# Reordering of the first pipeline steps: second node quad, hidden-layer matmuls, filter values and messages

A Trainium2 kernel in Tile, reviewed for correctness before it was run.

## The reference

~~~python
import numpy as np
import jax
import jax.numpy as jnp
def _softmax(x, axis=-1):
    return jax.nn.softmax(x, axis=axis)
def _gelu(x):
    return jax.nn.gelu(x, approximate=True)
def _silu(x):
    return jax.nn.silu(x)
def _sigmoid(x):
    return jax.nn.sigmoid(x)
def _layernorm(x, axis=-1, eps=1e-05):
    m = jnp.mean(x, axis=axis, keepdims=True)
    v = jnp.var(x, axis=axis, keepdims=True)
    return (x - m) / jnp.sqrt(v + eps)
def _scatter_add(tgt, idx, src, axis=0):
    return tgt.at[idx].add(src)
def _segment_sum(src, seg, n):
    return jax.ops.segment_sum(src, seg, n)
kernel_name = 'mk_gnn_preln_d1_gnn_r8_e6f850'
def setup_inputs(seed: int=0):
    np.random.seed(seed)
    _w = jnp.asarray
    def _rec_inputs():
        import jax
        import jax.numpy as jnp
        _gk = jax.random.key(seed)
        x = -0.000202 + 1 * jax.random.normal(jax.random.fold_in(_gk, 1), (12500, 128), jnp.float32)
        _s = jax.random.randint(jax.random.fold_in(_gk, 2), (200000,), 0, 12500, jnp.int32)
        _d = jax.random.randint(jax.random.fold_in(_gk, 3), (200000,), 0, 12500, jnp.int32)
        _loop = jnp.arange(12500, dtype=jnp.int32)
        src = jnp.concatenate([_s, _d, _loop])
        dst = jnp.concatenate([_d, _s, _loop])
        _o = jnp.argsort(dst, stable=True)
        src = src[_o]
        dst = dst[_o]
        edge_attr_20 = -8.62073e-06 + 0.999901 * jax.random.normal(jax.random.fold_in(_gk, 12), (412500, 20), jnp.float32)
        edge_weight = jax.random.uniform(jax.random.fold_in(_gk, 13), (412500,), jnp.float32, 0.0, 0.999999)
        return (x, src, dst, edge_attr_20, edge_weight)
    x, src, dst, edge_attr_20, edge_weight = _rec_inputs()
    def _L0_gnn_setup():
        import jax, jax.numpy as jnp
        import numpy as np
        N_ATOMS = 6250
        N_EDGES = 200000
        N_ATOM_BASIS = 128
        N_RBF = 20
        N_FILTERS = 128
        LOG2 = 0.6931471805599453
        def ssp(x):
            return jax.nn.softplus(x) - LOG2
        key = jax.random.key(seed)
        ks = jax.random.split(key, 16)
        x = jax.random.normal(ks[0], (N_ATOMS, N_ATOM_BASIS), dtype=jnp.float32)
        f_ij = jax.random.normal(ks[1], (N_EDGES, N_RBF), dtype=jnp.float32)
        rcut_ij = jax.random.uniform(ks[2], (N_EDGES,), dtype=jnp.float32)
        idx_i = jnp.sort(jax.random.randint(ks[3], (N_EDGES,), 0, N_ATOMS))
        idx_j = jax.random.randint(ks[4], (N_EDGES,), 0, N_ATOMS)
        s = lambda fi: 1.0 / np.sqrt(fi)
        W_in2f = jax.random.normal(ks[5], (N_ATOM_BASIS, N_FILTERS), dtype=jnp.float32) * s(N_ATOM_BASIS)
        W_f1 = jax.random.normal(ks[6], (N_RBF, N_FILTERS), dtype=jnp.float32) * s(N_RBF)
        b_f1 = jnp.zeros((N_FILTERS,), dtype=jnp.float32)
        W_f2 = jax.random.normal(ks[7], (N_FILTERS, N_FILTERS), dtype=jnp.float32) * s(N_FILTERS)
        b_f2 = jnp.zeros((N_FILTERS,), dtype=jnp.float32)
        W_o1 = jax.random.normal(ks[8], (N_FILTERS, N_ATOM_BASIS), dtype=jnp.float32) * s(N_FILTERS)
        b_o1 = jnp.zeros((N_ATOM_BASIS,), dtype=jnp.float32)
        W_o2 = jax.random.normal(ks[9], (N_ATOM_BASIS, N_ATOM_BASIS), dtype=jnp.float32) * s(N_ATOM_BASIS)
        b_o2 = jnp.zeros((N_ATOM_BASIS,), dtype=jnp.float32)
        return {'x': x, 'f_ij': f_ij, 'rcut_ij': rcut_ij, 'idx_i': idx_i, 'idx_j': idx_j, 'W_in2f': W_in2f, 'W_f1': W_f1, 'b_f1': b_f1, 'W_f2': W_f2, 'b_f2': b_f2, 'W_o1': W_o1, 'b_o1': b_o1, 'W_o2': W_o2, 'b_o2': b_o2}
    _L0_gnn_all = _L0_gnn_setup()
    _L0_gnn_in = {k: v for k, v in _L0_gnn_all.items() if k in ('W_in2f', 'W_f1', 'b_f1', 'W_f2', 'b_f2', 'W_o1', 'b_o1', 'W_o2', 'b_o2')}
    del _L0_gnn_all
    return {'x': x, 'src': src, 'dst': dst, 'edge_attr_20': edge_attr_20, 'edge_weight': edge_weight, 'L0_gnn_W_in2f': _L0_gnn_in['W_in2f'], 'L0_gnn_W_f1': _L0_gnn_in['W_f1'], 'L0_gnn_b_f1': _L0_gnn_in['b_f1'], 'L0_gnn_W_f2': _L0_gnn_in['W_f2'], 'L0_gnn_b_f2': _L0_gnn_in['b_f2'], 'L0_gnn_W_o1': _L0_gnn_in['W_o1'], 'L0_gnn_b_o1': _L0_gnn_in['b_o1'], 'L0_gnn_W_o2': _L0_gnn_in['W_o2'], 'L0_gnn_b_o2': _L0_gnn_in['b_o2']}
def reference(x, src, dst, edge_attr_20, edge_weight, L0_gnn_W_in2f, L0_gnn_W_f1, L0_gnn_b_f1, L0_gnn_W_f2, L0_gnn_b_f2, L0_gnn_W_o1, L0_gnn_b_o1, L0_gnn_W_o2, L0_gnn_b_o2):
    import jax
    import jax.numpy as jnp
    def _L0_gnn_ref(x, f_ij, rcut_ij, idx_i, idx_j, W_in2f, W_f1, b_f1, W_f2, b_f2, W_o1, b_o1, W_o2, b_o2):
        import jax, jax.numpy as jnp
        import numpy as np
        N_ATOMS = 6250
        N_EDGES = 200000
        N_ATOM_BASIS = 128
        N_RBF = 20
        N_FILTERS = 128
        LOG2 = 0.6931471805599453
        def ssp(x):
            return jax.nn.softplus(x) - LOG2
        h = x @ W_in2f
        Wij = ssp(f_ij @ W_f1 + b_f1) @ W_f2 + b_f2
        Wij = Wij * rcut_ij[:, None]
        x_ij = h[idx_j] * Wij
        agg = jax.ops.segment_sum(x_ij, idx_i, num_segments=h.shape[0])
        out = ssp(agg @ W_o1 + b_o1) @ W_o2 + b_o2
        return out
    h = jnp.maximum(_layernorm(x, axis=-1), 0.0)
    x = x + _L0_gnn_ref(h, edge_attr_20, edge_weight, src, dst, L0_gnn_W_in2f, L0_gnn_W_f1, L0_gnn_b_f1, L0_gnn_W_f2, L0_gnn_b_f2, L0_gnn_W_o1, L0_gnn_b_o1, L0_gnn_W_o2, L0_gnn_b_o2)
    return x
~~~

## The kernel before

This version passed the check below.

Parts that the change does not touch are left out, as marked.

~~~python
from contextlib import ExitStack
import concourse.bass as bass
import concourse.tile as tile
from concourse import mybir
from concourse.ap import dram_disjoint_views
from concourse.masks import make_identity
from concourse._compat import with_exitstack
F32 = mybir.dt.float32
BF16 = mybir.dt.bfloat16
F16 = mybir.dt.float16
I32 = mybir.dt.int32
AF = mybir.ActivationFunctionType
ALU = mybir.AluOpType
PSUM = bass.MemoryType.PSUM
P = 128
TG = 16
CH = 512
NCHUNK = TG * P // CH
QT = CH // P
SEGS = (88, 44, 30, 14, 14, 8, 4)
XK = 300
RW = P + 1
VIEWS = 16
BG = 8
ZR = 8
ZN = 1
WR = 42
PK = 2
HOLD = 16
BACK = 16
UT = 6
BIG = float(1 << 11)
EPS = 1e-5
FIRST = 64
NEAR = 2 * P
# ... lines 36 to 58 left out
):
    nc = tc.nc
    N, D = x.shape
    NG = f_t.shape[0]
    RBF = w_f1.shape[0]
    NT = NG * TG
    assert D == P and src_t.shape == (P, NT)
    NTILE = ceil_div(N, P)
    SUMT = ceil_div(N + P, P)
    parts = next(n for n in range(3, SUMT + 1) if SUMT % n == 0)
    const = ctx.enter_context(tc.tile_pool(name="const", bufs=1))
    NBLK = NTILE
    NFLAG = 6 * len(SEGS) + 9
    QB = QT * NBLK
    assert sum(SEGS) == NG
    NCH = ceil_div(n_edges, CH)
    class Segment:
        def __init__(self, k):
# ... lines 77 to 91 left out
            self.clears = []
            self.cleared = self.c0 + (self.c1 - self.c0) // 2 if k == 0 else self.c0
        def tiles(self, b):
            return self.T + (self.b0 <= b < self.b1)
        def row(self, b):
            return (b * self.T + min(max(b - self.b0, 0), self.b1 - self.b0)) * P
    def sbuf(name, shape, dtype=F32):
        return const.tile(shape, dtype, name=name)
    def spread(t, n):
        return t[:, None, :].to_broadcast([t.shape[0], n, P])
    QN = QT * P
    NQ = ceil_div(N, QN)
    NC = NG * NCHUNK
    NPART = ceil_div(NC, P)
    WP = 3 * WR
# ... lines 107 to 111 left out
    for c in range(NC):
        n = c // PK * PK * CH * N // n_edges
        table_of.append(0 if n < QN - NEAR - P else min(n // QN, NQ - 1) + 1)
    ident = sbuf("ident", [P, P])
    eps = sbuf("eps", [P, 1])
# ... lines 117 to 139 left out
    ln = ctx.enter_context(tc.tile_pool(name="ln", bufs=2))
    state = ctx.enter_context(tc.tile_pool(name="state", bufs=1))
    early_room = state.tile([P, NTILE * P], F32, name="early_room", tag="agg")
# ... lines 143 to 149 left out
    NP = NC // PK
# ... lines 151 to 156 left out
    def load_x(q):
        n = min(QT, NTILE - q * QT)
        full = min(n, N // P - q * QT)
        xb = ln.tile([P, QT, P], F32, name="xb")
# ... lines 161 to 171 left out
    def bounds(i, engine):
        h = heads[i]
        c0 = h.start
        while c0 < h.stop:
            t = table_of[c0 * PK]
            c1 = next((c for c in range(c0, h.stop) if table_of[c * PK] != t), h.stop)
            engine.memset(base[:, c0:c1], float(tables[t][0]))
            engine.memset(last_w[:, c0:c1], float(tables[t][1] - WR))
# ... lines 180 to 195 left out
    def relative(k):
        n = parts_c[k][1]
        d0 = ln.tile([P, 1], F32, name="d0")
# ... lines 199 to 203 left out
    def ranges(psum):
        ends = ln.tile([P, 2, NPART], F32, name="ends", bufs=1)
# ... lines 206 to 214 left out
        worst = ln.tile([P, 1], F32, name="worst_rel", bufs=1)
        nc.vector.tensor_reduce(worst, ends, axis=mybir.AxisListType.XY, op=ALU.max)
        nbad = psum.tile([P, QT, P], F32, name="nbad", tag="acc")[:1, 0, :1]
        nc.tensor.matmul(nbad, worst, ones, start=True, stop=True)
        nc.vector.tensor_copy(bad[:, NFLAG - 3:NFLAG - 2], nbad)
    def constants():
# ... lines 221 to 252 left out
        for t in range(QT):
            nc.vector.memset(turn[:, :, t:t + 1], -1.0 if t % 2 else 1.0)
        nc.vector.tensor_scalar(prow_i, prow_i, 7, None, op0=ALU.logical_shift_right)
        nc.vector.tensor_copy(prow, prow_i)
        nc.vector.scalar_tensor_tensor(after, ident, BIG, after, op0=ALU.mult, op1=ALU.add)
        nc.vector.tensor_scalar(rest_of, after, -1.0, 1.0, op0=ALU.mult, op1=ALU.add)
    def biases(psum):
        nc.vector.tensor_scalar(nbf1, bf1, -1.0, None, op0=ALU.mult)
        b12 = psum.tile([P, QT, P], F32, name="b12", tag="acc")[:, 0, :]
# ... lines 262 to 268 left out
    def late_biases(psum):
        nc.vector.tensor_scalar(nbo1, bo1, -1.0, None, op0=ALU.mult)
        b12 = psum.tile([P, QT, P], F32, name="b12_out", tag="acc")[:, 0, :]
# ... lines 272 to 275 left out
    def make_h(q, psum):
        n = min(QT, NTILE - q * QT)
        xb = early.pop(q, None)
        if xb is None:
            xb = load_x(q)
            for _ in range(3):
                yield
        st = ln.tile([P, QT, 6], F32, name="st")
        mv = ln.tile([P, QT, 2], F32, name="mv")
# ... lines 285 to 287 left out
        rs = ln.tile([P, QT], F32, name="rs")
# ... lines 289 to 291 left out
        ve = ln.tile([P, QT], F32, name="ve")
        nc.vector.tensor_scalar(ve[:, :n], mv[:, :n, 1], EPS, -0.5, op0=ALU.add, op1=ALU.mult)
        r2 = ln.tile([P, QT], F32, name="r2")
# ... lines 295 to 302 left out
        xps = psum.tile([P, QT, P], F32, name="xps", tag="acc")
        for i in range(n):
            nc.tensor.transpose(xps[:, i, :], xb[:, i, :], ident)
        xT = ln.tile([P, QT, P], F32, name="xT")
        nc.scalar.activation(xT[:, :n, :], xps[:, :n, :], AF.Relu)
        yield
        hps = psum.tile([P, QT, P], F32, name="hps", tag="acc")
        for i in range(n):
            nc.tensor.matmul(hps[:, i, :], xT[:, i, :], win, start=True, stop=True)
        hb = ln.tile([P, QT, 3, P], BF16, name="hb")
# ... lines 313 to 345 left out
    def x_pieces(t0, n):
        n0 = t0 * P
        full = min(n, N // P - t0)
        rest = N - n0 - full * P if full < n else 0
        pieces = []
        if full:
# ... lines 352 to 362 left out
    def finish(t0, n, sT, quad, psum, z, xo=None, bank=("v", 3)):
        pieces = x_pieces(t0, n)
        if xo is None:
            xo = quad.tile([P, QT, P], F32, name="xo", bufs=6)
# ... lines 367 to 370 left out
        a_n = quad.tile([P, 2, CH], F32, name="a_out", tag="a", bufs=2)[:, 0, :n * P]
        r_n = quad.tile([P, 2, CH], F32, name="r_out", tag="r", bufs=3)[:, 0, :n * P]
# ... lines 373 to 377 left out
        v = psum.tile([P, QT, P], F32, name="v_out", tag=bank[0], bufs=bank[1])
# ... lines 379 to 387 left out
    def anyway(edge, quad, psum):
        none = edge.tile([P, SUMT // parts * P], F32, name="none", bufs=1)
# ... lines 390 to 393 left out
        with tc.For_i(0, NG, 1) as g:
            f = edge.tile([P, CH], F32, name="f")
# ... lines 396 to 399 left out
            for name, t in (("src", src_t), ("dst", dst_t)):
                e = edge.tile([P, TG], I32, name=name)
                nc.sync.dma_start(e, t[:, bass.ds(g * TG, TG)])
                ends.append(e)
            rcut = edge.tile([P, TG], F32, name="rcut")
            nc.sync.dma_start(rcut, rcut_t[:, bass.ds(g * TG, TG)])
            src = edge.tile([P, TG], F32, name="src_f")
            nc.vector.tensor_copy(src, ends[0])
            a = edge.tile([P, NCHUNK, CH], F32, name="a")
            r = edge.tile([P, NCHUNK, CH], F32, name="r")
            for c in range(NCHUNK):
                z = psum.tile([P, 2, CH], F32, name="z")[:, 0, :]
# ... lines 412 to 415 left out
            count = edge.tile([P, TG], F32, name="count")
            other = edge.tile([P, TG], F32, name="other")
            row = edge.tile([P, TG], I32, name="row")
            for t in range(TG):
                c, i = divmod(t, QT)
                nodes = psum.tile([P, P], F32, name="nodes")
                nc.tensor.transpose(nodes, src[:, t:t + 1].to_broadcast([P, P]), ident)
                same = quad.tile([P, P], F32, name="same")
                nc.vector.tensor_scalar(same, nodes, src[:, t:t + 1], rcut[:, t:t + 1],
                                        op0=ALU.is_equal, op1=ALU.mult)
                mark = quad.tile([P, P], F32, name="mark")
# ... lines 427 to 435 left out
                near = quad.tile([P, 3, P], BF16, name="near")
# ... lines 437 to 439 left out
                v = psum.tile([P, P], F32, name="v", bufs=3)
                nc.tensor.matmul(v, r[:, c, i * P:(i + 1) * P], wf2, start=True, stop=True)
                hg = quad.tile([P, P], F32, name="hg")
                nc.vector.tensor_add(hg, near[:, 1, :], near[:, 2, :])
                nc.vector.tensor_add(hg, hg, near[:, 0, :])
                m = quad.tile([P, P], F32, name="m")
                nc.vector.tensor_add(m, v, bf2)
                nc.vector.tensor_mul(m, m, hg)
                acc = psum.tile([P, P], F32, name="acc")
                nc.tensor.matmul(acc, same, m, start=True, stop=True)
                o = quad.tile([P, P], F32, name="o")
# ... lines 451 to 454 left out
        for t0 in range(0, NTILE, QT):
            n = min(QT, NTILE - t0)
            o = quad.tile([P, QT, P], F32, name="s_out")
            nc.sync.dma_start(o[:, :n, :], sums[t0 * P:(t0 + n) * P, :].rearrange("(c p) f -> p c f", p=P))
            tps = psum.tile([P, QT, P], F32, name="t_out", tag="nodes")
            for i in range(n):
                nc.tensor.transpose(tps[:, i, :], o[:, i, :], ident)
            sT = quad.tile([P, QT, P], F32, name="sT")
            nc.scalar.activation(sT[:, :n, :], tps[:, :n, :], AF.Copy)
            z = psum.tile([P, 2, CH], F32, name="z_out", tag="z")[:, 0, :]
            for _ in finish(t0, n, sT[:, :n, :].rearrange("p c f -> p (c f)"), quad, psum, z):
                pass
    with tc.tile_pool(name="edge", bufs=2) as edge, tc.tile_pool(
        name="quad", bufs=3
    ) as quad, tc.tile_pool(name="psum", bufs=1, space=PSUM) as psum, tc.tile_pool(name="state_ps", bufs=1, space=PSUM) as state_ps:
        NB = 2
        SB = 8
        kept = {}
        free = state_ps.tile([P, CH], F32, name="free")[:, :QB]
        free_v = free.rearrange("p (t b) -> p t b", b=NBLK)
        numbers = state_ps.tile([P, CH], F32, name="numbers")
        count_ps, bo2_ps = numbers[:, :P], numbers[:, P:2 * P]
        third = numbers[:, 2 * P:].rearrange("p (b f) -> p b f", f=P)
        def clear(seg):
# ... lines 479 to 494 left out
            for b in range(full, NBLK):
                low = seg.low if b < NBLK - 1 else seg.low_last
                half = seg.tiles(b) * P // 2
                n = (half - 2 * low) // ZR
# ... lines 499 to 504 left out
        def behind(inst, k, i):
            if k - BACK >= 0:
                tc.add_manual_dep(inst.ins, puts[(k - BACK) * QT + i],
# ... lines 508 to 510 left out
        class Group:
            def __init__(self, g):
                self.g = g
                self.seg = next(s for s in segs if s.g0 * NCHUNK <= g * NCHUNK < s.c1)
                self.n = min(NCHUNK, NCH - g * NCHUNK)
                if g % NB == 0:
                    f = edge.tile([P, NB, CH], F32, name="f")
# ... lines 518 to 521 left out
                if i % SB == 0:
                    w = min(SB, ceil_div(self.seg.c1, NCHUNK) - g) * TG
                    cols = slice(g * TG, g * TG + w)
                    src_i = edge.tile([P, SB * TG], I32, name="src_i")
                    nc.sync.dma_start(src_i[:, :w], src_t[:, cols])
                    rcut = edge.tile([P, SB * TG], F32, name="rcut")
# ... lines 528 to 533 left out
                self.rel = edge.tile([WP, NCHUNK, CH], BF16, name="rel", bufs=4)
# ... lines 535 to 540 left out
            def rows(self, c):
# ... lines 542 to 547 left out
                at = k // PK - heads[i].start
                if not kept.get("starts"):
                    top = tables[t][1]
                    n = next((n for n in range(1, HOLD) if at + n == shifts[i].shape[1]
                              or tables[table_of[k + n * PK]][1] != top), HOLD)
                    _, starts = nc.values_load_multi_w_load_instructions(
# ... lines 554 to 556 left out
                    kept["starts"] = list(starts)
                start = kept["starts"].pop(0)
                self.near[c] = edge.tile([WP, P], BF16, name="near", bufs=8)
                nc.sync.dma_start(self.near[c], h3_t[t][bass.ds(start, WR), :]
# ... lines 561 to 564 left out
            def edges(self):
                if len(self.cols) == 3:
                    w, src_i, _ = self.cols
                    part = edge.tile([P, SB * TG], I32, name="part")
                    nc.vector.tensor_scalar(part[:, :w], src_i[:, :w], 7, None,
                                            op0=ALU.logical_shift_right)
                    blk = edge.tile([P, SB * TG], F32, name="blk")
                    nc.vector.tensor_copy(blk[:, :w], part[:, :w])
                    nc.vector.tensor_scalar(src_i[:, :w], src_i[:, :w], P - 1, None,
                                            op0=ALU.bitwise_and)
                    place = edge.tile([P, SB * TG], F32, name="place")
# ... lines 576 to 578 left out
            def starts(self):
                if len(self.cols) == 5:
                    w, blk = self.cols[0], self.cols[3]
                    seg = self.seg
                    row = edge.tile([P, 2, SB * TG], F32, name="row_of")
# ... lines 584 to 592 left out
                    start = edge.tile([P, SB * TG], F32, name="start")
# ... lines 594 to 604 left out
            def hidden(self, c):
                z = psum.tile([P, 2, CH], F32, name="z")
                for k in range(2):
# ... lines 608 to 610 left out
                    if k == 1:
                        behind(mm, self.g * NCHUNK + c - LZ, 3)
                self.pair[c] = z
            def hidden_log(self, c):
                z = self.pair[c]
                a = quad.tile([P, 2, CH], F32, name="a", bufs=2)
# ... lines 617 to 620 left out
            def half_log(self, k):
                if k == 0:
                    self.half = self.pair[0], quad.tile([P, 2, CH], F32, name="a", bufs=2)
# ... lines 624 to 626 left out
            def half_end(self, k):
                if k == 0:
                    self.pair[0] = quad.tile([P, 2, CH], F32, name="r")
# ... lines 630 to 632 left out
            def hidden_end(self, c):
                z, a = self.pair[c]
                r = quad.tile([P, 2, CH], F32, name="r")
                nc.vector.scalar_tensor_tensor(r, z, nbf1, a, op0=ALU.max, op1=ALU.add)
                self.pair[c] = r
            def blocks(self, c):
                inb = quad.tile([P, QT, NBLK], F16, name="inb")
# ... lines 640 to 644 left out
            def rank(self, c):
                seg = self.seg
                if c == 0:
                    self.top = edge.tile([P, TG], F32, name="top")
                    self.slot = edge.tile([P, TG], I32, name="slot", bufs=8)
# ... lines 650 to 659 left out
            def rank_end(self, c):
# ... lines 661 to 676 left out
                if c == self.n - 1 or self.g == 0:
                    w = slice(c * QT if self.g == 0 else 0, (c + 1) * QT)
                    top = self.top[:, w]
                    nc.vector.scalar_tensor_tensor(top, top, -BIG,
# ... lines 681 to 688 left out
            def used(self):
                used = state.tile([1, QT, NBLK], F32, name="used")
                nc.vector.tensor_copy(used.rearrange("p t b -> p (t b)"), free[0:1, :])
                return used
            def limit(self, k, op, bound, used):
                ext = state.tile([1, 1], F32, name="ext")
                nc.vector.tensor_reduce(ext, used, axis=mybir.AxisListType.XY,
                                        op=ALU.max if op == ALU.is_gt else ALU.min)
                nc.vector.tensor_scalar(bad[:, k:k + 1], ext, float(bound), None, op0=op)
            def window(self, c):
                at = quad.tile([WP, CH], BF16, name="at")
# ... lines 700 to 702 left out
            def bias(self, c):
                v = psum.tile([P, QT, P], F32, name="v", bufs=3)
                nc.scalar.activation(v, spread(bf12, QT), AF.Copy)
                return v
            def value(self, c, v):
                r = self.pair[c // 2 * 2][:, c % 2, :]
                k = self.g * NCHUNK + c - 1
# ... lines 710 to 716 left out
            def pick(self, c, at, ps):
                near = self.near.pop(c)
                k = self.g * NCHUNK + c - 2
                for i in range(QT):
# ... lines 721 to 724 left out
            def picked(self, c, ps):
                hg = quad.tile([P, QT, P], F32, name="hg")
# ... lines 727 to 731 left out
            def message(self, c, v, hg):
                o = quad.tile([P, QT, RW], F32, name="o", bufs=BACK)
# ... lines 734 to 736 left out
            def scatter(self, c, after=None):
                views = self.seg.views
                o = self.o.pop(c)
                for i in range(QT):
                    j = c * QT + i
# ... lines 742 to 748 left out
                    if i == 0 and after is not None:
                        tc.add_manual_dep(
# ... lines 751 to 754 left out
                    if i == 0 and self.g * NCHUNK + c == self.seg.cleared:
                        for name in self.seg.clears:
                            tc.add_manual_dep(
# ... lines 758 to 761 left out
        class Collect:
            def __init__(self, seg):
# ... lines 764 to 766 left out
                while b < NBLK:
                    T = seg.tiles(b)
                    n = next(n for n in (4, 2, 1) if n == 1 or n * T <= UT and b % n == 0
                             and b + n <= NBLK and seg.tiles(b + n - 1) == T)
                    k = ceil_div(T, UT)
# ... lines 772 to 776 left out
            def load(self, u):
# ... lines 778 to 781 left out
                m = edge.tile([P, UT, RW], F32, name="m", bufs=7)
# ... lines 783 to 788 left out
            def compare(self, u, engine=nc.vector):
                _, nb, _, nt = self.units[u]
                n = nb * nt
                to = edge.tile([P, UT, P], F32, name="to", bufs=5)
                m = self.m[u]
                if engine is nc.vector:
                    nc.vector.tensor_tensor(to[:, :n, :],
                                            count_ps[:, None, :].to_broadcast([P, n, P]),
                                            m[:, :n, P:].to_broadcast([P, n, P]),
                                            op=ALU.is_equal)
                else:
                    for j in range(n):
                        engine.tensor_scalar(to[:, j, :], places, m[:, j, P:], None,
                                             op0=ALU.is_equal)
                self.to[u] = to
            def add(self, u):
                b0, nb, t0, nt = self.units[u]
                m, to = self.m.pop(u), self.to.pop(u)
                for j in range(nb * nt):
                    b, t = b0 + j // nt, t0 + j % nt
                    if b % QT == 0 and t == 0:
                        self.few = QT if "rest" in kept else 2
                    few = self.few
                    i = b % few
# ... lines 813 to 816 left out
                    if t == self.seg.tiles(b) - 1 and (i == few - 1 or b == NBLK - 1):
                        self.done.append((b, few))
                        owed.append(self)
            def room(self, q):
                if self.few == QT:
                    tag, bufs = BANKS[q % len(BANKS)]
                    return psum.tile([P, QT, P], F32, name="acc", tag=tag, bufs=bufs)
                if "acc" not in kept:
                    kept["acc"] = psum.tile([P, QT, P], F32, name="acc", tag="acc")
                    kept["turn"] = 0
                kept["turn"] += 1
                i = kept["turn"] % 3
                return third if i == 2 else kept["acc"][:, 2 * i:2 * i + 2, :]
            def ends(self, u):
                b0, nb, t0, nt = self.units[u]
                b = b0 + nb - 1
                return t0 + nt == self.seg.tiles(b) and (b % QT == QT - 1 or b == NBLK - 1)
            def keep(self):
                for b, few in self.done:
                    b0 = b // few * few
                    acc = self.acc.pop(b // few)
                    if "agg" not in kept:
                        kept["agg"] = state.tile([P, NBLK, P], F32, name="agg")
                    sums_b = kept["agg"][:, b0:b + 1, :]
                    if self.seg is segs[0]:
                        nc.scalar.activation(sums_b, acc[:, :b + 1 - b0, :], AF.Copy)
                    else:
                        nc.vector.tensor_add(sums_b, sums_b, acc[:, :b + 1 - b0, :])
                self.done = []
        BANKS = [("acc", 1), ("v", 3)]
        groups = {}
        NEXT = table_of.index(1) - 1
        LG, LW, LR, LZ = 12, 6, 6, 4
        DELAY, BEYOND = BACK + 1, 20
        HEAD = (0, 2, 4)
        def of(k):
            return groups[k // NCHUNK], k % NCHUNK
        hgs, ats, vs, bs = {}, {}, {}, {}
        summed = []
        owed = []
        made = {}
        def part(name, upto, make):
            for j in range(made.get(name, -1) + 1, min(upto, NCH - 1) + 1):
                make(*of(j))
                made[name] = j
        def pairs(make):
            return lambda g, c: None if c % 2 else make(g, c)
        def rows(g, c):
            g.rows(c)
        def blocks(g, c):
            if c == 0:
                g.columns()
            g.blocks(c)
        def hidden(g, c):
            g.hidden(c)
        def hidden_log(g, c):
            g.hidden_log(c)
        def hidden_end(g, c):
            g.hidden_end(c)
        def window(g, c):
            g.window(c)
            ats[g.g * NCHUNK + c] = g.at_w
        def group(j):
            if j not in groups and j < NG:
                groups[j] = Group(j)
        def ranks(j):
            if 0 <= j < NCH:
                g, c = of(j)
                g.rank(c)
                yield
                g.rank_end(c)
        tops, ps = [], {}
        waiting = []
        LAG, PACED = 1, 24
        def step(k, units=()):
            def has(j):
                return 0 <= j < NCH
            for j in range(max(groups) + 1, min(k + LG, 2 * k + 8) // NCHUNK + 1):
                group(j)
            part("rows", min(k + LW, 2 * k + 5, NEXT if k < NEXT - 3 else NCH), rows)
            for c, u in units:
                c.load(u + AHEAD)
            def message(k):
                g, c = of(k)
                g.message(c, vs.pop(k), hgs.pop(k))
                waiting.append(k)
                scatter(k)
            def scatter(k, after=None):
                while waiting and (waiting[0] < PACED or k >= NCH - PACED // 2
                                   or after is not None and waiting[0] <= k - LAG):
                    j = waiting.pop(0)
                    g, c = of(j)
                    g.scatter(c, after if j >= PACED and k < NCH - PACED // 2 else None)
            if k in vs:
                message(k)
            if not k:
                next(h[1])
            for r in tops:
                for _ in r:
                    pass
            tops.clear()
            def keep():
                for c in owed:
                    c.keep()
                owed.clear()
            if k >= NCH and not units:
                keep()
            if has(k + 1):
                g, c = of(k + 1)
                hgs[k + 1] = g.picked(c, ps.pop(k + 1))
                if k + 1 not in vs:
                    vs[k + 1] = g.value(c, bs.pop(k + 1))
                    scatter(k, kept["v"])
            if k in HEAD:
                part("log", k + LZ - 1, pairs(hidden_log))
            if has(k + 2):
                g, c = of(k + 2)
                if k + 2 not in ps:
                    ps[k + 2] = psum.tile([P, QT, P], F32, name="picked", tag="v", bufs=3)
                g.pick(c, ats.pop(k + 2), ps[k + 2])
                if k + 2 > 0:
                    bs[k + 2] = g.bias(c)
            part("window", k + 3, window)
            if k not in HEAD:
                part("end", min(k + LZ - 2, made.get("log", -1)), pairs(hidden_end))
            part("blocks", min(k + LR + 1, 2 * k + 3), blocks)
            for c, u in units:
                c.compare(u)
                if k >= NCH:
                    keep()
            if k < NCH:
                keep()
            if 0 <= k < HEAD[-1]:
                message(k + 1)
            upto = max(made["rank"], min(k + LR, 2 * k + 3))
            ready = [ranks(j) for j in range(made["rank"] + 1, upto + 1)]
            made["rank"] = upto
            for r in ready[:-1]:
                for _ in r:
                    pass
            for r in ready[-1:]:
                next(r, None)
                tops.append(r)
            if k in HEAD:
                part("end", made["log"] - 1, pairs(hidden_end))
            elif k != -1:
                part("log", min(k + LZ - 1, made["hidden"]), pairs(hidden_log))
            if k not in HEAD[:-1]:
                part("hidden", k + LZ, pairs(hidden))
            for c, u in units:
                if summed:
                    summed[0].add(summed[1])
                summed[:] = c, u
        zeros = {}
        units = {}
        collects = [Collect(seg) for seg in segs]
        AHEAD = 3
        clears = [(seg, d) for seg in segs for d in clear(seg)]
        due = [seg.cleared - 20 if seg is segs[0] else seg.c0 - 10 for seg in segs]
        todo = [sum(seg is s for s, _ in clears) for seg in segs]
        t0, i = 8, 0
        while i < len(segs):
            j = max(range(i, len(segs)), key=lambda j: sum(todo[i:j + 1]) / (due[j] - t0))
            n = sum(todo[i:j + 1])
            for m in range(n):
                zeros.setdefault(t0 + m * (due[j] - t0) // n, []).append(clears.pop(0))
            t0, i = due[j], j + 1
        at = [min(seg.c1 + DELAY, NCH) for seg in segs[:-1]]
        work = [sum(seg.tiles(b) for b in range(NBLK)) for seg in segs[:-1]]
        end = NCH + BEYOND
        rate = {}
        while len(rate) < len(at):
            n = len(at) - len(rate)
            j = max(range(n), key=lambda j: sum(work[j:n]) / (end - at[j]))
            for i in range(j, n):
                rate[i] = sum(work[j:n]) / (end - at[j])
            end = at[j]
        pos = 0.0
        todo = []
        for i, c in enumerate(collects[:-1]):
            for u, (_, nb, _, nt) in enumerate(c.units):
                pos = max(pos, at[i])
                todo.append((int(pos), c, u))
                pos += nb * nt / rate[i]
        i, k = 0, todo[0][0]
        units[k] = [todo[0][1:]]
        while i < len(todo):
            k += 1
            while i < len(todo) and todo[i][0] < k:
                if i + 1 < len(todo):
                    units.setdefault(k, []).append(todo[i + 1][1:])
                else:
                    units.setdefault(k, [])
                i += 1
                if todo[i - 1][1].ends(todo[i - 1][2]):
                    break
        def x_ahead(homes, engine, b):
            pending = []
            for q, xo in homes:
                n = min(QT, NTILE - q * QT)
                pieces = x_pieces(q * QT, n)
                x_load(xo, pieces)
                xs[q] = xo
                pending.append((xo, pieces))
                yield
                yield
                if len(pending) > 2:
                    x_bias(*pending.pop(0), engine, b)
            for w in pending:
                yield
                x_bias(*w, engine, b)
        def as_quad(t):
            return t.rearrange("p (c f) -> p c f", f=P)
        xs = {}
        NX, NOW = 8, 5
        def early_homes():
            for q in range(NX):
                if q < 6:
                    yield q, ln.tile([P, QT, P], F32, name="xo", tag=("xb", "xT", "left")[q // 2],
                                     bufs=2)
                else:
                    t = ln.tile([P, QT, 3, P], BF16, name="xo", tag="hb", bufs=2)
                    yield q, as_quad(t.rearrange("p c k f -> p (c k f)")[:, :2 * CH].bitcast(F32))
        def late_homes():
            for q in range(NX, NX + 12, 2):
                if q < NX + 8:
                    t = edge.tile([P, NCHUNK, CH], BF16, name="xr", tag="rel", bufs=4)
                    t = t.rearrange("p c e -> p (c e)").bitcast(F32)
                else:
                    t = edge.tile([P, NB, CH], F32, name="xf", tag="f")
                    t = t.rearrange("p b e -> p (b e)")
                for i in range(2):
                    yield q + i, as_quad(t[:, i * CH:(i + 1) * CH])
            for q in range(NX + 12, NX + 14):
                yield q, quad.tile([P, QT, P], F32, name="xh", tag="hg")
            for q in range(NX + 14, NQ):
                t = quad.tile([P, QT, RW], F32, name="xm", tag="o", bufs=BACK)
                yield q, t[:, :, :P]
        def rest():
            first_load(1)
            part_load(1)
            late_loads()
            yield from bounds(1, nc.vector)
            shift(1)
            for k in range(1, NPART):
                relative(k)
                if k + 1 < NPART:
                    part_load(k + 1)
                yield
                yield
                rel_store(k)
                for _ in range(4):
                    yield
            yield from ranges(psum)
            late_biases(psum)
            nc.scalar.activation(bo2_ps, bo2, AF.Copy)
        def side():
            others = rest()
            for i in range(1000):
                if i % 9 == 0 and 2 + i // 9 < NQ:
                    quads.append(make_h(2 + i // 9, psum))
                for m in list(quads):
                    if next(m, 1):
                        quads.remove(m)
                if i >= 5 and next(others, 1) and not quads and 2 + i // 9 >= NQ:
                    return
                yield
        with tc.manual_schedule():
            constants()
            nc.scalar.activation(count_ps, places, AF.Copy)
            h = [make_h(q, psum) for q in range(2)]
            next(h[0])
            next(h[0])
            relative(0)
            shift(0)
            group(0)
            early[1] = load_x(1)
            next(h[0])
            groups[0].edges()
            next(h[0])
            part("hidden", 0, hidden)
            groups[0].blocks(0)
            made["blocks"] = 0
            next(h[0])
            groups[0].half_log(0)
            next(h[0])
            part("rows", 3, rows)
            biases(psum)
            bs[0] = groups[0].bias(0)
            groups[0].half_log(1)
            made["log"] = 0
            ready = ranks(0)
            next(ready)
            groups[0].starts()
            groups[0].half_end(0)
            part("window", 0, window)
            vs[0] = groups[0].value(0, bs.pop(0))
            next(ready, None)
            made["rank"] = 0
            groups[0].half_end(1)
            made["end"] = 0
            group(1)
            aside = side()
            x_early = x_ahead(early_homes(), nc.vector, bo2_ps)
            for k in range(-3, max(NCH, max(units) + 1)):
                for seg, d in zeros.get(k, ()):
                    seg.clears.append(nc.sync.dma_start(*d).ins.name)
                now = units.get(k, ())
                for c, u in now:
                    if u == 0:
                        for i in range(AHEAD):
                            c.load(i)
                if k == NCH:
                    kept["rest"] = True
                step(k, now)
                if k >= 0:
                    for m in h:
                        next(m, None)
                if k > NEXT - 3:
                    next(aside, None)
                if k >= XK:
                    next(x_early, None)
            summed[0].add(summed[1])
            for c in owed:
                c.keep()
            owed.clear()
            worst = state.tile([1, 1], F32, name="worst")
            nc.vector.tensor_reduce(worst, bad, axis=mybir.AxisListType.X, op=ALU.max)
            nc.vector.tensor_copy(flag, worst)
            for _ in x_early:
                pass
            late = []
            for q, xo in late_homes():
                xs[q] = xo
                late.append((xo, x_pieces(q * QT, min(QT, NTILE - q * QT))))
            for w in late[:NOW]:
                x_load(*w)
            for w in late[:NOW]:
                x_bias(*w, nc.gpsimd, bo2)
            last = collects[-1]
            z = psum.tile([P, 2, CH], F32, name="z_out", tag="z")
            outs = []
            for q in range(NQ):
                n = min(QT, NTILE - q * QT)
                sT = kept["agg"][:, q * QT:q * QT + n, :].rearrange("p c f -> p (c f)")
                outs.append(finish(q * QT, n, sT, quad, psum, z[:, q % 2, :], xs[q]))
            def stages(q):
                for d in (1, 2, 3, 4, 5):
                    if 0 <= q - d < NQ:
                        next(outs[q - d], None)
            def x_next(u):
                for w in x_due.pop(u - 3, ()):
                    x_bias(*w, nc.gpsimd, bo2)
                if u % 3 < 2 and NOW < len(late):
                    w = late.pop(NOW)
                    x_load(*w)
                    x_due[u] = [w]
            x_due = {}
            for u in range(5):
                last.load(u)
                if u > 1:
                    x_next(u - 6)
            last.compare(0)
            last.compare(1)
            q = 0
            for u in range(len(last.units)):
                last.load(u + 5)
                x_next(u)
                if u + 2 < len(last.units):
                    last.compare(u + 2, nc.gpsimd if u > 6 and u % 2 else nc.vector)
                done = last.done
                last.done = []
                last.add(u)
                if done:
                    now, last.done = last.done, done
                    last.keep()
                    last.done = now
                    stages(q)
                    q += 1
            last.keep()
            owed.clear()
            for q in range(q, NQ + 5):
                stages(q)
    missed = nc.values_load(flag[0:1, 0:1], min_val=0, max_val=P)
    with tc.If(missed > 0):
        with tc.tile_pool(name="any_e", bufs=2) as edge, tc.tile_pool(
            name="any_q", bufs=2
        ) as quad, tc.tile_pool(name="any_ps", bufs=1, space=PSUM) as psum:
            anyway(edge, quad, psum)
_WEIGHTS = ["W_in2f", "W_f1", "b_f1", "W_f2", "b_f2", "W_o1", "b_o1", "W_o2", "b_o2"]
def kernel(**inputs):
    import numpy as np
    import concourse.bacc as bacc
    from concourse.bass_utils import run_bass_kernel_spmd
    x = np.ascontiguousarray(inputs["x"])
    edge_attr = np.asarray(inputs["edge_attr_20"])
    n_edges, n_rbf = edge_attr.shape
    size = TG * P
    pad = -n_edges % size
    def padded(a, spread=0):
        more = np.arange(pad, dtype=a.dtype) * spread % x.shape[0]
        return np.concatenate([np.asarray(a), more.astype(a.dtype)])
    def by_partition(a):
        return np.ascontiguousarray(a.reshape(-1, P).T)
    dst = np.pad(np.asarray(inputs["dst"]), (0, pad), mode="edge")
    f_t = np.pad(edge_attr, ((0, pad), (0, P // NCHUNK - n_rbf)))
    f_t = f_t.reshape(-1, NCHUNK, CH, P // NCHUNK).transpose(0, 1, 3, 2)
    arrays = {
        "x": x,
        "src_t": by_partition(padded(inputs["src"], P)),
        "dst_t": by_partition(dst),
        "dst_c": dst.reshape(-1, CH),
# ... lines 1229 to 1234 left out
    args = [
        nc.dram_tensor(f"in_{k}", a.shape, mybir.dt.from_np(a.dtype), kind="ExternalInput").ap()
        for k, a in arrays.items()
    ]
    args.append(nc.dram_tensor("out_0", x.shape, F32, kind="ExternalOutput").ap())
# ... lines 1240 to 1244 left out
~~~

## The change

The change shortens the start of the edge pipeline. `make_h(1)`, which the first chunks do not need, no longer competes with them and starts only after step 6. At steps 1 and 3 the next hidden pair is issued earlier within the step and the odd chunk's filter value one step earlier, so its message can follow in the next step. The early-message rule is extended by one step, to chunk 5, to match.

~~~diff
--- before.py
+++ after.py
@@ -908,10 +908,8 @@
                     g, c = of(j)
                     g.scatter(c, after if j >= PACED and k < NCH - PACED // 2 else None)
             if k in vs:
                 message(k)
-            if not k:
-                next(h[1])
             for r in tops:
                 for _ in r:
                     pass
             tops.clear()
@@ -935,8 +933,11 @@
                     ps[k + 2] = psum.tile([P, QT, P], F32, name="picked", tag="v", bufs=3)
                 g.pick(c, ats.pop(k + 2), ps[k + 2])
                 if k + 2 > 0:
                     bs[k + 2] = g.bias(c)
+                if k in (1, 3):
+                    part("hidden", k + LZ, pairs(hidden))
+                    vs[k + 2] = g.value(c, bs.pop(k + 2))
             part("window", k + 3, window)
             if k not in HEAD:
                 part("end", min(k + LZ - 2, made.get("log", -1)), pairs(hidden_end))
             part("blocks", min(k + LR + 1, 2 * k + 3), blocks)
@@ -945,9 +946,9 @@
                 if k >= NCH:
                     keep()
             if k < NCH:
                 keep()
-            if 0 <= k < HEAD[-1]:
+            if 0 <= k <= HEAD[-1]:
                 message(k + 1)
             upto = max(made["rank"], min(k + LR, 2 * k + 3))
             ready = [ranks(j) for j in range(made["rank"] + 1, upto + 1)]
             made["rank"] = upto
@@ -1129,9 +1130,9 @@
                 if k == NCH:
                     kept["rest"] = True
                 step(k, now)
                 if k >= 0:
-                    for m in h:
+                    for m in h[:1] if k <= HEAD[-1] + 1 else h:
                         next(m, None)
                 if k > NEXT - 3:
                     next(aside, None)
                 if k >= XK:
~~~

## The check

The check is the build for the chip, then a run in the instruction-level simulator with its race detector on. The run must end, and the outputs must be finite and agree with the reference within bounds. The ways it can end:

A. it passes
B. a data race: two accesses to the same memory (SBUF, PSUM or DRAM) that nothing orders, a PSUM bank conflict among them
C. a semaphore race: a wait that different increments can meet, or an increment or clear that is not ordered with a wait and can change what the wait sees
D. deadlock or hang: instructions wait on each other for ever, whether the build finds the cycle, the simulator stops, or the run times out
E. NaN or inf turns up in an output or on the way
F. wrong values: finite, but they differ from the reference by more than the check allows
G. a read of memory that was never written or still holds another tile's data, or an access out of bounds
H. the build refuses the kernel: no space, an operand or instruction that the hardware rules do not allow, or a check of the builder such as low-precision accumulation
I. the chip stops the program with an error

## The review, before the run

The head steps were traced under `tc.manual_schedule()`, taking program order as the order in which slots are taken and released.

**Least trusted: table 1 in DRAM, `h3_t[1]`.**
- `table_of` turns to 1 where c' * 512 * 12500 // 412500 >= 128. c'=8 gives 124 and c'=10 gives 155, so the first such chunk is 10 and `NEXT` is 9.
- `NEXT if k < NEXT - 3 else NCH` therefore releases rows 10 to 12 at step 6.
- Before the change `h[1]` had been advanced seven times by then. Now it has been advanced zero times, because `h[:1] if k <= HEAD[-1] + 1` starts it only after step 6. These window reads precede its stores in program order.
- What is actually read matters. Chunks 10 to 18, the most that can be issued by step 12, have destination nodes from about 155 to 295. With `WR = 42` the windows end near 320.
- Those rows are in quad 0 (nodes below 512), which `h[0]` writes, and `h[0]` is still advanced at every step. Rows from 512 up are first reached near chunk 30, issued at step 24, long after `h[1]` has finished.
- The late `h[1]` stores become write-after-read against register-addressed reads. Tile tracks this as a wait on earlier DMAs, so it costs time but forms no cycle.
- The store lines are not shown, so this rests on `make_h(0)` filling its own rows of table 1.

**PSUM tag `z`, one buffer of two banks.** Each `hidden` must follow the previous pair's `hidden_end`.
- `end(2)` closes step 0, and `hidden(4)` is now in the middle of step 1.
- `log(4)` moves into step 1, because `min(k + LZ - 1, made["hidden"])` is now min(4, 5).
- `end(4)` closes step 2, `hidden(6)` is in step 3, and `log(6)` is in step 3.
- `end(6)` comes in step 4 before `hidden(8)`. The slot is always free.

**PSUM tag `v`, three buffers.**
- Step 1 holds vs2, ps3 and bs3. `value(3)` turns bs3 into vs3 in place and takes no slot.
- `message(2)` and `picked(3)` free two slots before ps4 and bs4 need them.
- Step 3 has the same shape. Step 4 holds vs5, ps6 and bs6, and `message(5)` frees one.
- Allocation and release order match the old version, so the banks seeded by `bias` have the same written-bits history as before.

**Operands of the early values.**
- `value(3)` reads `pair[2]` of group 0, finished by `end(2)`.
- `value(5)` reads `pair[0]` of group 1, finished by `end(4)` at step 2.
- `hidden(4)` and `hidden(6)` replace other `pair` entries.

**Messages run once each.**
- Chunks 1 to 5 go out at steps 0 to 4, and 6 at step 6 through `if k in vs`.
- `hgs[5]` is made in step 4 before `message(5)`.
- The skipped `scatter(k, kept["v"])` loses nothing: `waiting[0] < PACED` (24) sends these chunks inside `message`.
- Group 1 slots need `rank_end(7)`, run from `tops` at the start of step 3, before `message(4)`.
- `puts` stays in chunk order, and `behind` names nothing before index 16.

**`h[1]` beside `h(2)`.**
- `h[1]` reaches compute stage j at step 5+j. `h(2)` starts at step 7 and spends three steps on its load, so it reaches stage j at step 9+j.
- The single `acc` bank is held from `xps` to the last read of `hps`, which looks like two or three stages. The gap is four, and `h` runs before `aside` in each step.
- `xb`, `xT` and `hb` have two slots. `h(2)` takes those of `h[0]`, and `h(3)` starts at step 16, when `h[1]` is done.

**Other reuse.**
- The third `f` tile (step 4) reuses the slot of groups 0 and 1, whose last reader `hidden(6)` is in step 3.
- `near` has at most five live tiles of eight at step 6.
- `r`, `a`, `hg` and `o` gain no extra live tiles.

Numerics are unchanged: same instructions and operands. The accumulation onto `bias` keeps its flags.

Chances: A 0.83, B 0.03, C 0.01, D 0.05, E 0.02, F 0.02, G 0.03, H 0.01, I 0.00.

Forecast: A

## The result

The version passed the check. It also gave the right result on a Trainium2 chip.

## An earlier try

An earlier version of this change produced NaN or inf:

~~~text
NonfiniteError: h3_1_89 has 16128 nan elements, 100%
~~~

From that version to this one:

~~~diff
--- before.py
+++ after.py
@@ -1124,20 +1124,21 @@
                     seg.clears.append(nc.sync.dma_start(*d).ins.name)
                 now = units.get(k, ())
                 for c, u in now:
                     if u == 0:
                         for i in range(AHEAD):
                             c.load(i)
                 if k == NCH:
                     kept["rest"] = True
                 step(k, now)
-                if k > HEAD[-1] + 1:
-                    next(h[1], None)
+                if k >= 0:
+                    for m in h[:1] if k <= HEAD[-1] + 1 else h:
+                        next(m, None)
                 if k > NEXT - 3:
                     next(aside, None)
                 if k >= XK:
                     next(x_early, None)
             summed[0].add(summed[1])
             for c in owed:
                 c.keep()
             owed.clear()
             worst = state.tile([1, 1], F32, name="worst")
~~~

## Which parts matter

Each of these was run through the same check:

- the change without its part at lines 912 to 913 (from `if not k:`) of the kernel before: passed the check
- the change without its part at lines 939 to 939 (from `part("window", k + 3, window)`) of the kernel before: passed the check
- the change without its part at lines 949 to 949 (from `if 0 <= k < HEAD[-1]:`) of the kernel before: passed the check

## Why

**The riskiest place is table 1 in DRAM.** `NEXT` is 9, so `rows` can first issue chunks 10 to 12, the first that read `h3_t[1]`, in step 6. Those reads need rows that `h[0]` has already stored. `h[0]` is advanced six times before the loop. The line `for m in h[:1] if k <= HEAD[-1] + 1 else h:` then advances it after each of steps 0 to 5, as the old `for m in h:` did. `h[1]`, now untouched until after step 6, owns nodes 512 to 1023. By the edge count, windows reach those nodes only near chunk 30.

The earlier try decides this point. Its loop had only `next(h[1], None)` under `if k > HEAD[-1] + 1`, so `h[0]` stopped after its six early advances. `h[1]` started at the same step as now. The diff between the two versions is that hunk alone. The result was `h3_1_89 has 16128 nan elements, 100%`. The count fits one window: `WR` * 3 * `P` = 42 * 3 * 128 = 16128, which is also the size of a `near` tile. So delaying `h[1]` was harmless and dropping `h[0]` was not.

**PSUM tag `z`, one buffer of two banks.** Each `hidden` of a new pair must follow the previous pair's `hidden_end`.
- `hidden_end(2)` runs in step 0 through `part("end", made["log"] - 1, pairs(hidden_end))`, before `hidden(4)` in step 1.
- `hidden_end(4)` runs in step 2, before `hidden(6)` in step 3.
- `hidden_end(6)` runs in step 4, ahead of the closing `part("hidden", k + LZ, pairs(hidden))`.

With `if k in (0, 2)` in place of `(1, 3)`, `hidden(4)` would ask for `z` in step 0 ahead of `hidden_end(2)`, its holder's last reader. `value(2)` would also find in `pair[2]` the `z` and `a` that `hidden_end` has yet to combine, not `r`. This is not run.

**PSUM tag `v`, three buffers.** In the middle of step 3 the buffers hold `vs[4]`, `ps[5]` and the `bs[5]` buffer that became `vs[5]`. `message(4)`, later in step 3, and `picked(5)`, in step 4, release two before `ps[6]` and `bs[6]` are taken in step 4. An early `value` adds no buffer, because it works in the one that `bias` took.

**Messages.** `message` pops `vs`, so `if k in vs` cannot send a chunk twice. With the old bound `0 <= k < HEAD[-1]`, chunk 5 goes out at the start of step 5, before new `v` tiles. That version was run and passed, so the extension is not needed for a right result.

**Other parts left out.** With `if not k: next(h[1])` kept, `h[1]` takes one stage in step 0 and rests until after step 6. That passed. Without the early `hidden` and `value` calls the kernel also passed. Each of the three parts can thus be left out singly with a right result; leaving out two together was not run.

**Not settled.** The new loop line was never left out on its own. The stores of `make_h`, most of its `yield` lines and the bodies of `value` and `pick` are not printed. The `acc` bank's spacing between `h[1]` and `h(2)` and the ordering of the late `h[1]` stores therefore rest on the passing run. No timing is shown.

## On a chip

This version also gave the right result on a Trainium2 chip. The Trainium skill's page "PSUM — Partial Sum Buffer" says that the written-bits persist from the previous kernel in the process and that ScalarE writes do not set them. One right run, with `b_f1` and `b_f2` zero as in the reference, therefore does not cover every earlier bit state for banks seeded with a nonzero `bf12` by `nc.scalar.activation(v, spread(bf12, QT), AF.Copy)`; whether an unprinted line already guards this is not shown.

## The review in hindsight

The forecast was right. The step that decided it was naming "table 1 in DRAM" as the place of least trust and closing it with "which `h[0]` writes, and `h[0]` is still advanced at every step". The earlier try failed when exactly that advance was missing, with a window-sized block of NaN read under a table-1 name.

The review also said openly that this "rests on `make_h(0)` filling its own rows of table 1". The earlier try supports that assumption.

Some closings go further than the printed code. "The accumulation onto `bias` keeps its flags" concerns `value`, whose body is left out. The claim that the `acc` bank is held for "two or three stages" is an estimate, since most of the `yield` lines in `make_h` are left out. The passing run is consistent with both but proves neither separately.

The traces of `z`, `v` and the messages agree with the leave-out runs: each version with one of the three head moves removed still passed.

## What to carry to other kernels

When a change delays one of several generators that are advanced together, check each of the others still receives every advance it had, and count the advances before the first reader of what it stores. Here a loop that stopped advancing the first generator left a DRAM window entirely unwritten, while starting the second only after step 6, with the first still advanced, passed. For a matmul moved earlier into a single-buffered PSUM tile, find the step that holds the previous tile's last reader and place the new first write after it.
